# A change to a kernel

A Trainium2 kernel in raw Bass. Each change is traced through the code before it is run; then its result is given, and at the end why.

## The inputs

From the reference program:

~~~python
kernel_name = 'mk_adj_resnorm_d2_adj_r2_647bff'
_drawn_inputs = setup_inputs
def setup_inputs(seed: int=0):
    np.random.seed(seed)
    _w = jnp.asarray
    def _rec_inputs():
        import jax
        import jax.numpy as jnp
        _gk = jax.random.key(seed)
        x = -0.0002928 + 1 * jax.random.normal(jax.random.fold_in(_gk, 1), (2048, 512), jnp.float32)
        _w = (1.0 + jnp.arange(2048, dtype=jnp.float32)) ** (-0.5)
        _w = _w / _w.mean()
        _pij = jnp.clip(0.0078125 * _w[:, None] * _w[None, :], 0.0, 1.0)
        _a = jax.random.uniform(jax.random.fold_in(_gk, 2), (2048, 2048)) < _pij
        _af = _a.astype(jnp.float32)
        adj = _af
        return (x, adj)
    x, adj = _rec_inputs()
    def _L0_gnn_setup():
        import jax, jax.numpy as jnp
        import numpy as np
        N = 2048
        D_IN = 512
        H = 16
        DH = D_IN // H
        ALPHA = 0.2
        MASK_VAL = -65500.0
        key = jax.random.key(seed)
        ks = jax.random.split(key, 7)
        x = jax.random.normal(ks[0], (N, D_IN), dtype=jnp.float32)
        adj = jax.random.randint(ks[1], (N, N), 0, 2).astype(jnp.float32)
        s = 1.0 / np.sqrt(D_IN)
        W_seq = jax.random.normal(ks[2], (D_IN, D_IN), dtype=jnp.float32) * s
        a1 = jax.random.normal(ks[3], (DH,), dtype=jnp.float32) / np.sqrt(DH)
        a2 = jax.random.normal(ks[4], (DH,), dtype=jnp.float32) / np.sqrt(DH)
        W_out = jax.random.normal(ks[5], (D_IN, D_IN), dtype=jnp.float32) * s
        b_out = jax.random.normal(ks[6], (D_IN,), dtype=jnp.float32) * 0.01
        return {'x': x, 'adj': adj, 'W_seq': W_seq, 'a1': a1, 'a2': a2, 'W_out': W_out, 'b_out': b_out}
    _L0_gnn_all = _L0_gnn_setup()
    _L0_gnn_in = {k: v for k, v in _L0_gnn_all.items() if k in ('W_seq', 'a1', 'a2', 'W_out', 'b_out')}
    del _L0_gnn_all
    def _L1_gnn_setup():
        import jax, jax.numpy as jnp
        import numpy as np
        N = 4096
        D = 512
        def adjacent_mat(adj):
            adj = adj + jnp.eye(adj.shape[0], dtype=adj.dtype)
            deg = jnp.sum(adj, axis=1)
            dinv = jnp.where(deg > 0, deg ** (-0.5), 0.0).astype(adj.dtype)
            return dinv[:, None] * adj * dinv[None, :]
        key = jax.random.key(seed)
        k1, k2 = jax.random.split(key)
        x = jax.random.normal(k1, (N, D), dtype=jnp.float32)
        Coefficient2 = 1e-08 * jnp.ones((N, N), dtype=jnp.float32)
        A = jax.random.uniform(k2, (N, N), dtype=jnp.float32)
        return {'x': x, 'Coefficient2': Coefficient2, 'A': A}
    _L1_gnn_all = _L1_gnn_setup()
    _L1_gnn_in = {k: v for k, v in _L1_gnn_all.items() if k in ()}
    del _L1_gnn_all
    return {'x': x, 'adj': adj, 'L0_gnn_W_seq': _L0_gnn_in['W_seq'], 'L0_gnn_a1': _L0_gnn_in['a1'], 'L0_gnn_a2': _L0_gnn_in['a2'], 'L0_gnn_W_out': _L0_gnn_in['W_out'], 'L0_gnn_b_out': _L0_gnn_in['b_out']}
def setup_inputs(seed=0):
    import zlib
    import numpy as np
    out = dict(_drawn_inputs(seed))
    spreads = {}
    factors = {}
    for name, (base, spread) in spreads.items():
        noise = np.random.default_rng([zlib.crc32(name.encode()), seed]).standard_normal(out[name].shape)
        drawn = base * np.exp(spread * noise) if base else spread * noise
        out[name] = jnp.asarray(drawn.astype(out[name].dtype))
    for name, factor in factors.items():
        out[name] = (out[name] * factor).astype(out[name].dtype)
    return out
~~~

## The kernel

This version passes the check below. Parts that the changes do not touch are left out, as marked.

~~~python
import numpy as np
# ... lines 2 to 8 stand in the diff
    N, D = x.shape
    NT = N // P
    H = 16
    DH = D // H
    DV = DH + 1
    KC = D // P
    SLOPE = 0.2
    EPS = 1e-5
    BIG = 2.0 ** 60
    SPLIT = 2.0 ** 11
    UNSPLIT = 1.0 / SPLIT
    TOP = 2.0 ** 14
# ... lines 21 to 34 stand in the diff
        def sb(name, shape, dt):
            return ctx.enter_context(nc.sbuf_tensor(name, shape, dt))
        def sem(name):
            return ctx.enter_context(nc.semaphore(name))
        MT = sb("MT", [P, NT, N], bf16)
        SEQ = sb("SEQ", [P, NT, H, DV], f32)
        X1 = SEQ[:, :, :, :].rearrange("p t h d -> p t (h d)")
        RG = sb("RG", [P, 8192], f32)
        adj_f = RG[:, 0:2 * N].rearrange("p (u n) -> p u n", u=2)
        G = RG[:, :].bitcast(bf16).rearrange("p (s n) -> p s n", s=NG)
# ... lines 45 to 51 stand in the diff
        WS = RZ[:, 4096:6144].rearrange("p (k d) -> p k d", k=KC)
        xs = RZ[:, 6144:7168].rearrange("p (u d) -> p u d", u=2)
        xT = RZ[:, 7168:8192].rearrange("p (u d) -> p u d", u=2)
        WO = RZ[:, 4096:6144].rearrange("p (k d) -> p k d", k=KC)
        wk = RZ[:, 0:4096].rearrange("p (b u d) -> p b u d", b=4, u=2)
        hT, xr, vv, ee = wk[:, 0], wk[:, 1], wk[:, 2], wk[:, 3]
        wk2 = RZ[:, 6144:8192].rearrange("p (b u d) -> p b u d", b=2, u=2)
        rr, v2x = wk2[:, 0], wk2[:, 1]
        PNB = 2 * NT * 6 * DV
        RP = sb("RP", [P, 3 * NT * P], f32)
        assert PNB // 2 + NT * 5 * DV <= 3 * NT * P
        PN = RP[:, 0:PNB // 2].bitcast(f16).rearrange("p (u t c d) -> p u t c d", u=2, t=NT, c=6)
        o = PNB // 2
        T = RP[:, o:o + NT * 2 * DV].rearrange("p (t e d) -> p t e d", t=NT, e=2)
        o += NT * 2 * DV
        V2 = RP[:, o:o + NT * 2 * DV].rearrange("p (t e d) -> p t e d", t=NT, e=2)
        o += NT * 2 * DV
# ... lines 69 to 74 stand in the diff
        HC = W5[:, 2:4, :]
        s1T = W5[0:H, :, :].rearrange("p k d -> p (k d)")
        lw, yw = W5[:, 0:2, :], W5[:, 2:4, :]
        idf = sb("idf", [P, P], f32)
        idb = sb("idb", [P, P], bf16)
        id2 = sb("id2", [P, P], bf16)
        mone = sb("mone", [P, 1], f32)
        ones = sb("ones", [P, NT], bf16)
# ... lines 83 to 93 stand in the diff
        EMP = sb("EMP", [P, NT], f32)
        DINV = sb("DINV", [P, NT], f32)
        DSX = sb("DSX", [P, NT], f32)
        DSZ = sb("DSZ", [P, NT], f32)
        DSL = sb("DSL", [P, NT], f32)
        NEr = sb("NEr", [NT, P], bf16)
        RD = sb("RD", [P, NT], f32)
        AV = sb("AV", [P, 2, DH], f32)
        WA = sb("WA", [P, KC, 2 * H], f32)
        bst = sb("bst", [P, 2, 6], f32)
        mv = sb("mv", [P, 2, 2], f32)
        vps = sb("vps", [P, 2], f32)
        rstd = sb("rstd", [P, 2], f32)
        mhalf = sb("mhalf", [P, NT], f32)
        RMAX = bass.bass_isa.ReduceOp.max
        pb = [ctx.enter_context(nc.psum_tensor(f"bank{i}", [P, 512], f32)) for i in range(8)]
        consts = sem("consts")
        wseq_in = sem("wseq_in")
        a_in = sem("a_in")
        x_in = [sem(f"x_in{u}") for u in range(2)]
        adj_in = [sem(f"adj_in{u}") for u in range(2)]
        xT_ps = sem("xT_ps")
        xT_sb = sem("xT_sb")
# ... lines 117 to 119 left out
        seq_sb = sem("seq_sb")
        s_sb = sem("s_sb")
        adjb_done = sem("adjb_done")
        mask_done = sem("mask_done")
        col_ps = sem("col_ps")
        mtA_ps = sem("mtA_ps")
        mtB_ps = sem("mtB_ps")
        mtA_sb = sem("mtA_sb")
        mtB_sb = sem("mtB_sb")
# ... lines 129 to 135 stand in the diff
        s1T_sb = sem("s1T_sb")
        s1_stored = sem("s1_stored")
        texp_in = sem("texp_in")
        texp_out = sem("texp_out")
        tabs_done = sem("tabs_done")
        ne_sb = sem("ne_sb")
# ... lines 142 to 148 left out
        pn_ready = sem("pn_ready")
        z_ready = sem("z_ready")
        g_ready = sem("g_ready")
        g_used = sem("g_used")
        lo_out = sem("lo_out")
        bank_free = sem("bank_free")
# ... lines 155 to 157 left out
        deg_done = sem("deg_done")
# ... lines 159 to 190 left out
        class Steps:
            def __init__(self, s):
                self.s, self.n, self.made = s, 0, 0
            def mark(self, ins):
                ins.then_inc(self.s, 1)
                self.n = self.n + 1
                self.made = self.made + 1
            def wait(self, eng):
                eng.wait_ge(self.s, self.n)
            def enter(self, i, start, per):
                self.base, self.start, self.per, self.made = self.n, start, per, 0
                self.n = i * per + (self.base - start * per)
            def leave(self, end):
                assert self.made == self.per
                self.n = self.base + (end - self.start) * self.per
        block = ctx.enter_context(nc.Block())
        DS = bass.ds
        def sums(b, n):
# ... lines 209 to 231 stand in the diff
            sp.dma_start(nonempty_row.rearrange("(t p) -> t p", p=P), NEr[:, :]).then_inc(ne_stored, 16)
            sp.wait_ge(s1_stored, 16)
# ... lines 234 to 249 stand in the diff
            sp.dma_start(BB, b_out.rearrange("(o d) -> o d", o=1).broadcast_to([P, D])).then_inc(bb_in, 16)
            def load_xr(t, u):
                sp.dma_start(xr[:, u, :], x[DS(t * P, P), :]).then_inc(xr_in[u], 16)
            def load_ap(t, u):
                sp.dma_start(APN[:, u, :, :],
                             adj.rearrange("(t p) i -> p t i", p=P)[:, :, DS(t * P, P)]).then_inc(ap_in[u], 16)
            sp.wait_ge(g_ready, H * NT)
            for u in range(2):
                load_xr(u, u)
            sp.wait_ge(g_used, H * NT + NG)
            sp.wait_ge(hid_done, H)
            for u in range(2):
                load_ap(u, u)
            with sp.Fori(1, NT // 2) as p:
                for u in range(2):
                    t = p * 2 + u
                    sp.wait_ge(var_done, t - 1)
                    load_xr(t, u)
            with sp.Fori(1, NT // 2) as p:
                for u in range(2):
                    t = p * 2 + u
                    sp.wait_ge(s2_done, t - 1)
                    load_ap(t, u)
            with sp.Fori(0, NT // 2) as p:
                for u in range(2):
                    t = p * 2 + u
                    sp.wait_ge(out_ready, t + 1)
                    sp.dma_start(out[DS(t * P, P), :], yw[:, u, :]).then_inc(out_st[u], 16)
            for u in range(2):
                sp.wait_ge(out_st[u], 16 * (NT // 2))
        @block.gpsimd
        def _(gp):
            own = Steps(pool)
            own.mark(gp.memset(idf[:, :], 0.0))
            own.mark(gp.memset(idb[:, :], 0.0))
            own.mark(gp.memset(id2[:, :], 0.0))
            own.mark(gp.memset(mone[:, :], -1.0))
# ... lines 287 to 299 stand in the diff
                if not first:
                    gp.wait_ge(g_used, h * NT + (NG - NT))
# ... lines 302 to 307 stand in the diff
                    gp.tensor_tensor(V2[:, :, e, :], seq_h, w, ALU.mult).then_inc(v2_ready, 1)
            def combine(h, first=False):
                gp.wait_ge(bank_free, h * NB + 2 * NB)
                for e, tab in enumerate((AA, BBT)):
                    w = tab[:, DS(h, 1), :].rearrange("p o t -> p (o t)").unsqueeze(2).broadcast_to([P, NT, DV])
                    own.mark(gp.tensor_tensor(T[:, :, e, :], T[:, :, e, :], w, ALU.mult))
                own.wait(gp)
                if not first:
                    gp.wait_ge(hid_done, h)
                gp.tensor_tensor(ND[:, :, :], T[:, :, 0, :], T[:, :, 1, :], ALU.add).then_inc(comb_ready, 1)
# ... lines 318 to 320 left out
            gp.wait_ge(deg_done, 1)
            gp.tensor_tensor(DINV[:, :], DINV[:, :], mhalf[:, :], ALU.pow).then_inc(pow_done, 1)
# ... lines 323 to 335 left out
            def rstd_of(t, u, ready, done):
                gp.wait_ge(ready, t + 1)
                gp.tensor_tensor(rstd[:, u:u + 1], vps[:, u:u + 1], mhalf[:, 0:1], ALU.pow).then_inc(done, 1)
            def x_minus_1(t, u):
                gp.wait_ge(xr_in[u], (t - u) * 8 + 16)
                gp.tensor_tensor(xr[:, u, :], xr[:, u, :], mone[:, :].broadcast_to([P, D]), ALU.add).then_inc(xm_done, 1)
# ... lines 342 to 346 left out
            own.wait(gp)
            own.mark(gp.tensor_tensor(S2P[:, 0, :, :], APN[:, 0, :, :], MT[:, :, 0:P], ALU.add))
            own.wait(gp)
            gp.tensor_tensor(S2P[:, 0, 0, :], S2P[:, 0, 0, :], id2[:, :], ALU.add).then_inc(s2_done, 1)
            rstd_of(0, 0, var_done, rstd_done)
            rstd_of(1, 1, var_done, rstd_done)
            with gp.Fori(1, NT // 2) as p:
                for u in range(2):
                    x_minus_1(p * 2 + u, u)
                    rstd_of(p * 2 + u, u, var_done, rstd_done)
            with gp.Fori(0, NT // 2) as p:
                for u in range(2):
                    rstd_of(p * 2 + u, u, var2_done, rstd2_done)
# ... lines 360 to 366 stand in the diff
                    last = tr(pb[u][:, k * P:(k + 1) * P], xs[:, u, k * P:(k + 1) * P], idf[:, :])
                last.then_inc(xT_ps, 1)
            def seq_product(t, u, bank_used=True, bank4_used=True, wa=False):
                pe.wait_ge(xT_sb, t + 1)
# ... lines 371 to 377 stand in the diff
                if bank4_used:
                    pe.wait_ge(s_sb, t)
                for k in range(KC):
                    last = mm(pb[4][:, 0:2 * H], xT[:, u, k * P:(k + 1) * P], WA[:, k, :], start=(k == 0), stop=(k == KC - 1))
                last.then_inc(s_ps, 1)
            def mask_tiles(t, u, banks_used=True):
                pe.wait_ge(adjb_done, t + 1)
                for j in range(NT):
                    last = mm(pb[7][:, j:j + 1], adj_b[:, u, j * P:(j + 1) * P], ones[:, 0:1], start=False, stop=True,
                              skip_group_check=True)
                last.then_inc(col_ps, 1)
                pe.wait_ge(mask_done, t + 1)
# ... lines 390 to 395 stand in the diff
                        last = tr(bk[:, jj * P:(jj + 1) * P], mask_b[:, u, j * P:(j + 1) * P], idb[:, :])
                    last.then_inc(ps, 1)
# ... lines 398 to 403 stand in the diff
            seq_product(1, 1, False)
            x_transpose(2, 0)
            mask_tiles(1, 1)
            with pe.Fori(1, NT // 2 - 1) as p:
                for u in range(2):
# ... lines 409 to 418 left out
            pe.wait_ge(seq_sb, NT)
            for t in range(NT):
                last = tr(pb[t // 4][0:H, (t % 4) * P:(t % 4 + 1) * P], S1[:, :, t], idf[:, :])
                if t % 4 == 3:
                    last.then_inc(s1T_ps, 1)
            tr(pb[4][0:NT, 0:P], EMP[:, :], idf[:, :]).then_inc(ne_ps, 1)
            pe.wait_ge(s1T_sb, KC)
            pe.wait_ge(ne_sb, 1)
# ... lines 427 to 450 stand in the diff
                for k in range(KC):
                    last = tr(pb[u][:, k * P:(k + 1) * P], HC[:, u, k * P:(k + 1) * P], idf[:, :])
                last.then_inc(hT_ps, 1)
            def out_product(t, u, bank_used=True):
                pe.wait_ge(hT_sb, t + 1)
                if bank_used:
                    pe.wait_ge(v_added, t - 1)
                for k in range(KC):
                    last = mm(pb[2 + u][:, :], hT[:, u, k * P:(k + 1) * P], WO[:, k, :], start=(k == 0), stop=(k == KC - 1))
                last.then_inc(o_ps, 1)
# ... lines 461 to 478 left out
            def product(t, u, free, free_at, ready, moving, done, each=None):
# ... lines 480 to 482 left out
                for j in range(NT):
                    if each is not None:
                        pe.wait_ge(each, j + 1)
                    for l in range(2):
                        last = mm(pb[4 + 2 * u + l][:, :], S2P[:, u, j, :], moving[:, l, j, :],
                                  start=(j == 0), stop=(j == NT - 1))
                last.then_inc(done, 1)
# ... lines 490 to 497 left out
            with pe.Fori(1, NT // 2) as p:
# ... lines 499 to 502 left out
        def _(sc):
            A = nc.scalar.activation
            def cast_adj(t, u, fresh=False):
                sc.wait_ge(adj_in[u], (t - u) * 8 + 16)
                if not fresh:
                    sc.wait_ge(col_ps, t - 1)
                    sc.wait_ge(mask_done, t - 1)
# ... lines 510 to 517 stand in the diff
            cast_adj(0, 0, True)
            cast_adj(1, 1, True)
            evacuate(0, 0)
            with sc.Fori(1, NT // 2) as p:
                for u in range(2):
                    cast_adj(p * 2 + u, u)
                    evacuate(p * 2 + (u - 1), 1 - u)
            evacuate(NT - 1, 1)
            for k in range(KC):
                sc.wait_ge(s1T_ps, k + 1)
                A(s1T[:, k * 512:(k + 1) * 512], pb[k][0:H, :], ACT.Copy, scale=-BIG).then_inc(s1T_sb, 1)
            sc.wait_ge(texp_in, 1)
            A(FF, EE, ACT.Exp, scale=SLOPE).then_inc(act, 1)
            A(AA, AA, ACT.Exp, scale=1.0 - SLOPE).then_inc(act, 1)
            A(BBT, BBT, ACT.Exp, scale=SLOPE - 1.0).then_inc(act, 1)
            sc.wait_ge(act, 3)
            A(EE, EE, ACT.Exp).then_inc(texp_out, 1)
            def low_sums(h, first=False):
                sc.wait_ge(g_used, h * NT + (NT + NG))
                if not first:
                    sc.wait_ge(comb_ready, h)
                for b in range(NB):
                    n = min(IB, NT - b * IB)
                    A(T[:, b * IB:b * IB + n, :, :], sums(b, n)[:, :, :, 1, :], ACT.Copy, scale=UNSPLIT).then_inc(lo_out, 1)
# ... lines 542 to 548 stand in the diff
                    if j in ACTZ:
                        n = ACTZ.index(j)
                        if n >= NZ:
                            sc.wait_ge(g_ready, h * NT + (ACTZ[n - NZ] + 1))
# ... lines 553 to 572 stand in the diff
                if not fresh:
                    sc.wait_ge(o_ps, t - 1)
                A(hT[:, u, :], pb[u][:, :], ACT.Copy).then_inc(hT_sb, 1)
            def copy_hid(t, u, fresh=False):
                if not fresh:
                    sc.wait_ge(hT_ps, t - 1)
                A(HC[:, u, :].rearrange("p (h d) -> p h d", d=DH),
                  SEQ[:, DS(t, 1), :, 0:DH].rearrange("p o h d -> p (o h) d"), ACT.Copy).then_inc(hc_done, 1)
            def elu_exp(t, u):
                sc.wait_ge(v_added, t + 1)
                A(ee[:, u, :], vv[:, u, :], ACT.Exp).then_inc(ex_done, 1)
            def high_x(t, u):
                sc.wait_ge(v2x_done, t + 1)
                A(XH[:, 0, DS(t, 1), :].rearrange("p o d -> p (o d)"), v2x[:, u, :], ACT.Copy, scale=UNSPLIT).then_inc(xh_done, 1)
            sc.wait_ge(g_ready, H * NT)
            sc.wait_ge(hid_done, H)
            sc.wait_ge(g_used, H * NT + NG)
            copy_hid(0, 0, True)
            copy_hid(1, 1, True)
            move_hT(0, 0, True)
            copy_hid(2, 0)
            move_hT(1, 1, True)
            def first_layer(t, u, n=None):
                if n is None or n < NT - 1:
# ... lines 597 to 612 stand in the diff
                if not fresh:
                    sc.wait_ge(yv_done, t - 1)
                A(lw[:, u, :], pb[5 + 2 * u][:, :], ACT.Copy, scale=DSL[:, DS(t, 1)]).then_inc(yl_done, 1)
            def high_z(t, u):
                sc.wait_ge(yv_done, t + 1)
                A(ZH[:, 0, DS(t, 1), :].rearrange("p o d -> p (o d)"), yw[:, u, :], ACT.Copy, scale=UNSPLIT).then_inc(zh_done, 1)
            sc.wait_ge(xl_done, NT)
# ... lines 620 to 622 left out
            with sc.Fori(1, NT // 2) as p:
# ... lines 624 to 626 left out
            def low_o(t, u, free, free_at):
                sc.wait_ge(o2_ps, t + 1)
                sc.wait_ge(free, free_at)
                A(lw[:, u, :], pb[5 + 2 * u][:, :], ACT.Copy, scale=UNSPLIT / ZS).then_inc(ol_done, 1)
            for u in range(2):
                low_o(u, u, yv_done, NT)
            with sc.Fori(1, NT // 2) as p:
                for u in range(2):
                    low_o(p * 2 + u, u, ov_done, p * 2 + (u - 1))
        @block.vector
        def _(ve):
            V = nc.vector
# ... lines 639 to 644 stand in the diff
                own.wait(ve)
# ... lines 646 to 655 stand in the diff
                own.mark(V.tensor_scalar(EMP[:, DS(t, 1)], RS[:, u:u + 1], 0.0, None, ALU.is_equal))
                V.tensor_copy(ROW[:, DS(t, 1)], RS[:, u:u + 1]).then_inc(row_done, 1)
                own.wait(ve)
                if not fresh:
                    ve.wait_ge(mtB_ps, t - 1)
                V.tensor_scalar(mask_b[:, u, :], adj_b[:, u, :], EMP[:, DS(t, 1)], None, ALU.max).then_inc(mask_done, 1)
                ve.wait_ge(s_ps, t + 1)
                V.tensor_copy(TAB[:, 0:2, :, DS(t, 1)].rearrange("p e h o -> p e (h o)"),
# ... lines 664 to 673 stand in the diff
            move_xT(0, 0, True)
# ... lines 675 to 690 stand in the diff
            ve.wait_ge(row_done, NT)
            own.mark(V.tensor_tensor(ROW[:, :], pb[7][:, 0:NT], ROW[:, :], ALU.add))
            own.wait(ve)
# ... lines 694 to 702 stand in the diff
            own.mark(V.tensor_scalar(BBT, AA, 0.0, None, ALU.max))
            own.wait(ve)
            own.mark(V.tensor_scalar(AA, AA, 0.0, None, ALU.min))
            own.wait(ve)
            V.tensor_scalar(S2, S2, BIG, None, ALU.mult).then_inc(texp_in, 1)
            own.mark(V.tensor_copy(SEQ[:, :, :, DH], VM[:, :].unsqueeze(1).broadcast_to([P, NT, H])))
            own.mark(V.reciprocal(RV[:, :], VM[:, :]))
            own.wait(ve)
            own.mark(V.tensor_scalar(RV[:, :], RV[:, :], TOP * SPLIT, None, ALU.mult))
            own.wait(ve)
            rvb = RV[:, :].unsqueeze(2).broadcast_to([P, H, NT])
# ... lines 714 to 716 left out
            own.wait(ve)
            V.memset(RD[:, :], 1.0).then_inc(tabs_done, 1)
            def low_operands(h, u):
# ... lines 720 to 722 left out
                own.wait(ve)
                V.tensor_scalar(PN[:, u, :, 2:4, :].rearrange("p t c d -> p t (c d)"),
                                PN[:, u, :, 4:6, :].rearrange("p t c d -> p t (c d)"), -1.0, None, ALU.mult).then_inc(pn_ready, 1)
            def high_sums(h):
                for b in range(NB):
                    n = min(IB, NT - b * IB)
                    ve.wait_ge(lo_out, h * NB + (b + 1))
                    V.tensor_tensor(T[:, b * IB:b * IB + n, :, :], sums(b, n)[:, :, :, 0, :], T[:, b * IB:b * IB + n, :, :],
                                    ALU.add).then_inc(bank_free, 1)
            def hidden_head(h):
                ve.wait_ge(comb_ready, h + 1)
                own.mark(V.reciprocal(RD[:, :], ND[:, :, DH]))
                own.wait(ve)
                V.scalar_tensor_tensor(SEQ[:, :, DS(h, 1), 0:DH].rearrange("p t o d -> p t (o d)"), ND[:, :, 0:DH],
                                       VM[:, DS(h, 1)], RD[:, :].unsqueeze(2).broadcast_to([P, NT, DH]),
                                       ALU.mult, ALU.mult).then_inc(hid_done, 1)
            def att_head(h, u, first=False, last=False):
                ve.wait_ge(s1b_in[u], (h - u) * 8 + 16)
                ve.wait_ge(kb_ready, h + 1)
                for j in range(NT):
                    s = (u * NT + j) % NG
                    ve.wait_ge(g_used, h * NT + (j + 1))
                    if j in ACTZ:
                        n = ACTZ.index(j)
                        ve.wait_ge(z_ready, h * NV + (n + 1))
                        V.tensor_tensor(G[:, s, :], Z[:, (u * NV + n) % NZ, :], MT[:, j, :], ALU.min).then_inc(g_ready, 1)
                    else:
                        V.scalar_tensor_tensor(G[:, s, :], S1B[:, u, :], KB[:, u, j:j + 1], MT[:, j, :],
                                               ALU.is_lt, ALU.mult).then_inc(g_ready, 1)
                    if j == AT_SUMS and not first:
                        high_sums(h - 1)
                    if j == AT_LOW and not last:
                        low_operands(h + 1, 1 - u)
                    if j == AT_HID and not first:
                        hidden_head(h - 1)
# ... lines 758 to 809 left out
            def first_layer(t, u, n=None):
                if n is None or n < NT:
                    add_bias(t, u)
                if n is None or 3 <= n:
                    low_x(t - 3, 1 - u)
                def before():
                    if n is None or 2 <= n < NT + 2:
                        normalise(t - 2, u)
                if n is None or 1 <= n <= NT:
                    elu_and_add(t - 1, 1 - u, before)
                else:
                    before()
# ... lines 822 to 874 left out
            def o_sum(t, u, between, fresh=False):
# ... lines 876 to 879 left out
                own.wait(ve)
                V.tensor_tensor(yw[:, u, :], yw[:, u, :], X1[:, DS(t, 1), 0:D].rearrange("p o d -> p (o d)"), ALU.add).then_inc(ov_done, 1)
                ve.wait_ge(ov_done, t + 1)
                norm_stats(yw[:, u, :], u, var2_done, between)
            def o_norm(t, u):
                ve.wait_ge(rstd2_done, t + 1)
                V.tensor_scalar(yw[:, u, :], yw[:, u, :], mv[:, u, 0:1], rstd[:, u:u + 1], ALU.subtract, ALU.mult).then_inc(out_ready, 1)
# ... lines 887 to 901 left out
def kernel(**inputs):
    import numpy as _np
    import concourse.bacc as _bacc
    from concourse import mybir as _mybir
    from concourse.bass_utils import run_bass_kernel_spmd as _run
    nc = _bacc.Bacc("TRN2", target_bir_lowering=False, num_devices=1)
    arrays, args = {}, []
    for name in _INS:
        a = _np.ascontiguousarray(inputs[name])
        arrays[f"in_{name}_dram"] = a
        args.append(nc.dram_tensor(f"in_{name}_dram", a.shape, _mybir.dt.from_np(a.dtype), kind="ExternalInput").ap())
    for i, (shape, dtype) in enumerate(_OUTS):
        dt = _mybir.dt.from_np(_np.dtype(dtype))
# ... lines 915 to 920 stand in the diff
~~~

## The check

Each version is built for the chip and then run in the instruction-level simulator with its race detector on. The run must end, and the outputs must be finite and agree with the reference within bounds. A version can fail by a data race, a semaphore race, a deadlock, NaN or inf, wrong values, a read of memory that it has not written, or a refusal by the build. The simulator fills memory that was never written with NaN and refuses most reads of bytes that still belong to an earlier tile.

## Change 1, to the kernel above

~~~diff
--- before.py
+++ after.py
@@ -2,7 +2,7 @@
 import concourse.bass as bass
 from concourse import mybir
 from contextlib import ExitStack
-def gat_then_normalised_adjacency(nc, x, adj, w_seq, a1, a2, w_out, b_out, out, s1_rows, nonempty_row):
+def gat_then_normalised_adjacency(nc, x, adj, w_seq, a1, a2, w_out, b_out, out, s1_rows, nonempty_row, xt_tiles):
     f32, bf16, f16 = mybir.dt.float32, mybir.dt.bfloat16, mybir.dt.float16
     ALU, ACT, AX = mybir.AluOpType, mybir.ActivationFunctionType, mybir.AxisListType
     P = 128
@@ -21,14 +21,19 @@
     XS = 2.0 ** 9
     ZS = 2.0 ** 4
     NG = 8
-    NZ = 4
+    NZ = 3
+    HP = 4
+    PAIRS = (H - HP) // 2
+    CP = 2 * DH
+    SEQ_AT = (4, 5, 7, 8, 10, 11, 13, 14)
     DIRECT = (3, 7, 11, 15)
     NV = NT - len(DIRECT)
     IB = 3
     NB = -(-NT // IB)
     HALF = NT // 2
+    assert len(SEQ_AT) == HALF
     ACTZ = [j for j in range(NT) if j not in DIRECT]
-    AT_SUMS, AT_HIGH, AT_LOW, AT_HID = 5, 8, 10, 13
+    AT_SEQ, AT_SUMS, AT_HIGH, AT_LOW, AT_HID = 4, 5, 8, 10, 13
     assert (2 * NV) % NZ == 0 and (2 * NT) % NG == 0
     ctx = ExitStack()
     with ctx:
@@ -45,7 +50,8 @@
         XH = RG[:, :].bitcast(f16).rearrange("p (l t d) -> p l t d", l=2, t=NT)
         RZ = sb("RZ", [P, 8192], f32)
         ZH = RZ[:, :].bitcast(f16).rearrange("p (l t d) -> p l t d", l=2, t=NT)
-        Z = RZ[:, 0:4096].bitcast(bf16).rearrange("p (s n) -> p s n", s=NZ)
+        Z = RZ[:, 0:NZ * N // 2].bitcast(bf16).rearrange("p (s n) -> p s n", s=NZ)
+        XT2 = RZ[:, NZ * N // 2:NZ * N // 2 + 2 * D].rearrange("p (u d) -> p u d", u=2)
         S1B = RZ[:, 4096:8192].rearrange("p (u n) -> p u n", u=2)
         adj_b = RZ[:, 0:2048].bitcast(bf16).rearrange("p (u n) -> p u n", u=2)
         mask_b = RZ[:, 2048:4096].bitcast(bf16).rearrange("p (u n) -> p u n", u=2)
@@ -69,6 +75,10 @@
         ND = RP[:, o:o + NT * DV].rearrange("p (t d) -> p t d", t=NT)
         APN = RP[:, 0:2 * NT * P].rearrange("p (u t i) -> p u t i", u=2, t=NT)
         S2P = RP[:, 2 * NT * P:3 * NT * P].bitcast(bf16).rearrange("p (u t i) -> p u t i", u=2, t=NT)
+        WP = sb("WP", [P, KC, CP], f32)
+        WSQ = RG[:, 4096:4096 + KC * D].rearrange("p (k d) -> p k d", k=KC)
+        XSQ = RG[:, 6144:6144 + D]
+        XNt = RG[:, 6144 + D:6144 + D + 2]
         W5 = sb("W5", [P, 4, D], f32)
         WAtmp = W5[:, :, :].rearrange("p k (h d) -> p (k h) d", d=DH)
         BB = W5[:, 0, :]
@@ -83,11 +93,15 @@
         NEB = sb("NEB", [P, N], bf16)
         TAB = sb("TAB", [P, 6, H, NT], f32)
         S1, S2, EE, FF, AA, BBT = (TAB[:, i] for i in range(6))
-        VMT = T[:, :, 0, 0:H]
+        XN = sb("XN", [P, NT], f32)
+        XM = sb("XM", [P, 2], f32)
         VM = sb("VM", [P, H], f32)
-        C2 = sb("C2", [P, H], f32)
+        RMX = sb("RMX", [P, H + 1], f32)
+        C2 = RMX[:, 0:H]
         RV = sb("RV", [P, H], f32)
-        red = sb("red", [P, 2, H], f32)
+        red = sb("red", [P, H + 1], f32)
+        onesf = sb("onesf", [P, P], f32)
+        half = sb("half", [P, H], f32)
         KB = sb("KB", [P, 2, NT], f32)
         RS = sb("RS", [P, 2], f32)
         ROW = sb("ROW", [P, NT], f32)
@@ -129,7 +143,16 @@
         dve = sem("dve_step")
         pool = sem("pool_step")
         act = sem("act_step")
-        vm_done = sem("vm_done")
+        wsq_done = sem("wsq_done")
+        wn_ps = sem("wn_ps")
+        wn_max = sem("wn_max")
+        wn_done = sem("wn_done")
+        xn_done = sem("xn_done")
+        xT_st = [sem(f"xT_st{u}") for u in range(2)]
+        xt2_in = [sem(f"xt2_in{u}") for u in range(2)]
+        wp_in = sem("wp_in")
+        seqp_ps = sem("seqp_ps")
+        seqp_sb = sem("seqp_sb")
         red_done = sem("red_done")
         allred = sem("allred")
         s1T_ps = sem("s1T_ps")
@@ -209,23 +232,31 @@
             return pb[b][:, 0:n * 4 * DV].rearrange("p (i e l d) -> p i e l d", i=n, e=2, l=2)
         @block.sync
         def _(sp):
+            def load_x(t, u):
+                sp.dma_start(xs[:, u, :], x[DS(t * P, P), :]).then_inc(x_in[u], 16)
+            load_x(0, 0)
             sp.dma_start(WS, w_seq.rearrange("(k p) d -> p k d", p=P)).then_inc(wseq_in, 16)
             for i, a in enumerate((a1, a2)):
                 sp.dma_start(AV[:, i, :], a.rearrange("(o d) -> o d", o=1).broadcast_to([P, DH])).then_inc(a_in, 16)
-            def load_x(t, u):
-                sp.dma_start(xs[:, u, :], x[DS(t * P, P), :]).then_inc(x_in[u], 16)
+            load_x(1, 1)
             def load_adj(t, u):
                 sp.dma_start(adj_f[:, u, :], adj[DS(t * P, P), :]).then_inc(adj_in[u], 16)
+            def store_xT(t, u):
+                sp.wait_ge(xT_sb, t + 1)
+                sp.dma_start(xt_tiles[:, DS(t, 1), :].rearrange("p o d -> p (o d)"), xT[:, u, :]).then_inc(xT_st[u], 16)
             for u in range(2):
-                load_x(u, u)
                 load_adj(u, u)
             with sp.Fori(1, NT // 2) as p:
                 for u in range(2):
                     t = p * 2 + u
+                    sp.wait_ge(xn_done, t - 1)
                     sp.wait_ge(xT_ps, t - 1)
                     load_x(t, u)
                     sp.wait_ge(adjb_done, t - 1)
                     load_adj(t, u)
+                    store_xT(t - 2, u)
+            for u in range(2):
+                store_xT(NT - 2 + u, u)
             sp.wait_ge(s1T_sb, KC)
             sp.dma_start(s1_rows[:, :], s1T).then_inc(s1_stored, 16)
             sp.wait_ge(ne_sb, 1)
@@ -234,16 +265,40 @@
             def load_s1(h, u):
                 sp.dma_start(S1B[:, u, :], s1_rows[DS(h, 1), :].broadcast_to([P, N])).then_inc(s1b_in[u], 16)
             sp.wait_ge(s_ps, NT)
+            sp.wait_ge(xn_done, NT)
+            for u in range(2):
+                sp.wait_ge(xT_st[u], 16 * (NT // 2))
             load_s1(0, 0)
             load_s1(1, 1)
             sp.wait_ge(ne_stored, 16)
             sp.dma_start(NEB[:, :], nonempty_row.rearrange("(o n) -> o n", o=1).broadcast_to([P, N])).then_inc(ne_in, 16)
-            with sp.Fori(1, H // 2) as p:
-                for u in range(2):
-                    h = p * 2 + u
-                    sp.wait_ge(z_ready, h * NV - NV)
-                    sp.wait_ge(g_ready, h * NT - NT)
-                    load_s1(h, u)
+            def next_s1(h, u):
+                sp.wait_ge(z_ready, h * NV - NV)
+                sp.wait_ge(g_ready, h * NT - NT)
+                load_s1(h, u)
+            def load_xt2(t):
+                sp.dma_start(XT2[:, t % 2, :], xt_tiles[:, t, :]).then_inc(xt2_in[t % 2], 16)
+            def load_wp(q):
+                sp.dma_start(WP[:, :, :], w_seq.rearrange("(k p) d -> p k d", p=P)[:, :, DS(q * CP, CP)]).then_inc(wp_in, 16)
+            sp.wait_ge(mtA_ps, NT)
+            sp.wait_ge(mtB_ps, NT)
+            load_wp(HP // 2)
+            for t in range(NT):
+                if t >= 2:
+                    sp.wait_ge(seqp_ps, t - 1)
+                load_xt2(t)
+                if t % HALF == HALF - 1:
+                    next_s1(2 + t // HALF, t // HALF)
+            with sp.Fori(1, PAIRS) as p:
+                sp.wait_ge(seqp_ps, p * NT)
+                load_wp(p + HP // 2)
+                for t in range(NT):
+                    sp.wait_ge(seqp_ps, p * NT + (t - 1))
+                    load_xt2(t)
+                    if t % HALF == HALF - 1:
+                        next_s1(p * 2 + (2 + t // HALF), t // HALF)
+            for h in range(2 * PAIRS + 2, H):
+                next_s1(h, h % 2)
             sp.wait_ge(z_ready, (H - 1) * NV)
             sp.wait_ge(g_ready, (H - 1) * NT)
             sp.dma_start(WO, w_out.rearrange("(k p) d -> p k d", p=P)).then_inc(wout_in, 16)
@@ -287,13 +342,18 @@
             gp.memset(ones[:, :], 1.0).then_inc(consts, 1)
             gp.memset(MT[:, 0, 0:P], 0.0).then_inc(consts, 1)
             gp.memset(mhalf[:, :], -0.5).then_inc(consts, 1)
+            own.mark(gp.memset(half[:, :], 0.5))
+            gp.memset(onesf[:, :], 1.0).then_inc(consts, 1)
             own.wait(gp)
             for m, one in ((idf, 1.0), (idb, 1.0), (id2, 2.0)):
                 gp.affine_select(out=m[:, :], in_=m[:, :], compare_op=ALU.not_equal, fill=one, base=0,
                                  pattern=[[-1, P]], channel_multiplier=1).then_inc(consts, 1)
+            gp.wait_ge(wn_max, 1)
+            gp.tensor_tensor(VM[:, :], VM[:, :], half[:, :], ALU.pow).then_inc(wn_done, 1)
             gp.wait_ge(red_done, 2)
-            gp.partition_all_reduce(VM[:, :], red[:, 0, :], P, RMAX).then_inc(allred, 1)
-            gp.partition_all_reduce(C2[:, :], red[:, 1, :], P, RMAX).then_inc(allred, 1)
+            own.mark(gp.partition_all_reduce(RMX[:, :], red[:, :], P, RMAX))
+            own.wait(gp)
+            gp.tensor_tensor(XM[:, 1:2], RMX[:, H:H + 1], half[:, 0:1], ALU.pow).then_inc(allred, 1)
             def prep(h, u, first=False):
                 if not (first and u == 0):
                     gp.wait_ge(pn_ready, h)
@@ -302,6 +362,7 @@
                     gp.wait_ge(z_ready, h * NV - NV)
                     gp.wait_ge(g_ready, h * NT - NT)
                 gp.tensor_copy(KB[:, u, :], S2[:, DS(h, 1), :].rearrange("p o t -> p (o t)")).then_inc(kb_ready, 1)
+                gp.wait_ge(seqp_sb, h + (2 - u))
                 seq_h = SEQ[:, :, DS(h, 1), :].rearrange("p t o d -> p t (o d)")
                 for e, tab in enumerate((EE, FF)):
                     w = tab[:, DS(h, 1), :].rearrange("p o t -> p (o t)").unsqueeze(2).broadcast_to([P, NT, DV])
@@ -360,7 +421,7 @@
         @block.tensor
         def _(pe):
             mm, tr = nc.tensor.matmul, nc.tensor.transpose
-            pe.wait_ge(consts, 6)
+            pe.wait_ge(consts, 7)
             def x_transpose(t, u):
                 pe.wait_ge(x_in[u], (t - u) * 8 + 16)
                 for k in range(KC):
@@ -371,7 +432,7 @@
                 if bank_used:
                     pe.wait_ge(seq_sb, t - 1)
                 for k in range(KC):
-                    last = mm(pb[2 + u][:, :], xT[:, u, k * P:(k + 1) * P], WS[:, k, :], start=(k == 0), stop=(k == KC - 1))
+                    last = mm(pb[2 + u][:, 0:HP * DH], xT[:, u, k * P:(k + 1) * P], WS[:, k, 0:HP * DH], start=(k == 0), stop=(k == KC - 1))
                 last.then_inc(seq_ps, 1)
                 if wa:
                     pe.wait_ge(wa_done, 1)
@@ -390,6 +451,8 @@
                 for half, (ps, evacuated, bank) in enumerate(((mtA_ps, mtA_sb, 5), (mtB_ps, mtB_sb, 6))):
                     if banks_used:
                         pe.wait_ge(evacuated, t)
+                    elif half:
+                        pe.wait_ge(wn_max, 1)
                     bk = pb[bank][:, :].bitcast(bf16)
                     for jj in range(HALF):
                         j = half * HALF + jj
@@ -398,6 +461,10 @@
             mm(pb[7][:, 0:NT], MT[:, 0, 0:P], ones[:, :], start=True, stop=True, skip_group_check=True)
             x_transpose(0, 0)
             pe.wait_ge(wseq_in, 16)
+            pe.wait_ge(wsq_done, 1)
+            for k in range(KC):
+                last = mm(pb[6][:, :], onesf[:, :], WSQ[:, k, :], start=(k == 0), stop=(k == KC - 1))
+            last.then_inc(wn_ps, 1)
             seq_product(0, 0, False, False, wa=True)
             x_transpose(1, 1)
             mask_tiles(0, 0, False)
@@ -427,24 +494,42 @@
             pe.wait_ge(mtA_sb, NT)
             pe.wait_ge(mtB_sb, NT)
             pe.sem_inc(g_used, NG)
-            with pe.Fori(0, H // 2) as p:
-                for u in range(2):
-                    h = p * 2 + u
-                    pe.wait_ge(pn_ready, h + 1)
-                    for j in range(NT):
-                        s = (u * NT + j) % NG
-                        pe.wait_ge(g_ready, h * NT + (j + 1))
-                        for i in range(NT):
-                            bank, c = i // IB, (i % IB) * 4 * DV
-                            if j == 0 and i % IB == 0:
-                                pe.wait_ge(bank_free, h * NB + (bank + 1))
-                            mm(pb[bank][:, c:c + 4 * DV], G[:, s, i * P:(i + 1) * P],
-                               PN[:, u, j, 0:4, :].rearrange("p c d -> p (c d)"),
-                               start=(j == 0 and i % IB == 0), stop=(j == NT - 1), skip_group_check=True)
-                            last = mm(pb[bank][:, c + 2 * DV:c + 4 * DV], MT[:, j, i * P:(i + 1) * P],
-                                      PN[:, u, j, 4:6, :].rearrange("p c d -> p (c d)"),
-                                      start=False, stop=(j == NT - 1), skip_group_check=True)
-                        last.then_inc(g_used, 1)
+            def seq_tile(p, u, n):
+                if n == 0:
+                    pe.wait_ge(seqp_sb, p * 2 + (1 + u))
+                    if u == 0:
+                        pe.wait_ge(wp_in, p * 16 + 16)
+                pe.wait_ge(xt2_in[n % 2], p * (8 * NT) + (16 * (HALF * u + n) // 2 - 8 * (n % 2) + 16))
+                for k in range(KC):
+                    last = mm(pb[6 + u][:, n * CP:(n + 1) * CP], XT2[:, n % 2, k * P:(k + 1) * P], WP[:, k, :],
+                              start=(k == 0), stop=(k == KC - 1))
+                last.then_inc(seqp_ps, 1)
+            def att_head(p, u, seq):
+                h = p * 2 + u
+                pe.wait_ge(pn_ready, h + 1)
+                for j in range(NT):
+                    s = (u * NT + j) % NG
+                    pe.wait_ge(g_ready, h * NT + (j + 1))
+                    for i in range(NT):
+                        bank, c = i // IB, (i % IB) * 4 * DV
+                        if j == 0 and i % IB == 0:
+                            pe.wait_ge(bank_free, h * NB + (bank + 1))
+                        mm(pb[bank][:, c:c + 4 * DV], G[:, s, i * P:(i + 1) * P],
+                           PN[:, u, j, 0:4, :].rearrange("p c d -> p (c d)"),
+                           start=(j == 0 and i % IB == 0), stop=(j == NT - 1), skip_group_check=True)
+                        last = mm(pb[bank][:, c + 2 * DV:c + 4 * DV], MT[:, j, i * P:(i + 1) * P],
+                                  PN[:, u, j, 4:6, :].rearrange("p c d -> p (c d)"),
+                                  start=False, stop=(j == NT - 1), skip_group_check=True)
+                    last.then_inc(g_used, 1)
+                    if seq and j in SEQ_AT:
+                        seq_tile(p, u, SEQ_AT.index(j))
+            pe.wait_ge(deg_done, 1)
+            with pe.Fori(0, PAIRS) as p:
+                for u in range(2):
+                    att_head(p, u, True)
+            with pe.Fori(PAIRS, H // 2) as p:
+                for u in range(2):
+                    att_head(p, u, False)
             pe.wait_ge(hid_done, H)
             pe.wait_ge(wout_in, 16)
             def hid_transpose(t, u):
@@ -510,8 +595,8 @@
                 A(adj_b[:, u, :], adj_f[:, u, :], ACT.Copy, accum_out=RS[:, u:u + 1]).then_inc(adjb_done, 1)
             def evacuate(t, u):
                 sc.wait_ge(seq_ps, t + 1)
-                A(SEQ[:, DS(t, 1), :, 0:DH].rearrange("p o h d -> p (o h) d"),
-                  pb[2 + u][:, :].rearrange("p (h d) -> p h d", d=DH), ACT.Copy).then_inc(seq_sb, 1)
+                A(SEQ[:, DS(t, 1), 0:HP, 0:DH].rearrange("p o h d -> p (o h) d"),
+                  pb[2 + u][:, 0:HP * DH].rearrange("p (h d) -> p h d", d=DH), ACT.Copy).then_inc(seq_sb, 1)
                 sc.wait_ge(mtA_ps, t + 1)
                 A(MT[:, 0:HALF, DS(t * P, P)],
                   pb[5][:, :].bitcast(bf16).rearrange("p (j i) -> p j i", i=P), ACT.Copy).then_inc(mtA_sb, 1)
@@ -542,7 +627,12 @@
             def high_operands(h, u):
                 sc.wait_ge(v2_ready, h * 2 + 2)
                 A(PN[:, u, :, 0:5:4, :], V2[:, :, :, :], ACT.Copy, scale=UNSPLIT).then_inc(hi_ready, 1)
-            def att_head(h, u, lows=2, first=False, last=False):
+            def move_seq(h, u):
+                v = 1 - u
+                sc.wait_ge(seqp_ps, h * HALF)
+                A(SEQ[:, v * HALF:(v + 1) * HALF, DS(h + (2 + u), 2), 0:DH],
+                  pb[6 + v][:, :].rearrange("p (t h d) -> p t h d", t=HALF, h=2), ACT.Copy).then_inc(seqp_sb, 1)
+            def att_head(h, u, lows=2, seq=True, first=False, last=False):
                 sc.wait_ge(s1b_in[u], (h - u) * 8 + 16)
                 sc.wait_ge(kb_ready, h + 1)
                 for j in range(NT):
@@ -553,20 +643,24 @@
                         elif not first:
                             sc.wait_ge(g_ready, h * NT + (ACTZ[n - NZ] + 1 - NT))
                         A(Z[:, (u * NV + n) % NZ, :], S1B[:, u, :], ACT.Relu, bias=KB[:, u, j:j + 1], scale=-1.0).then_inc(z_ready, 1)
+                    if j == AT_SEQ and seq:
+                        move_seq(h, u)
                     if j == AT_SUMS and lows:
                         low_sums(h - 1, first=(lows == 1))
                     if j == AT_HIGH and not last:
                         high_operands(h + 1, 1 - u)
             sc.wait_ge(mtA_ps, NT)
             sc.wait_ge(mtB_ps, NT)
+            sc.wait_ge(seq_sb, NT)
+            sc.sem_inc(seqp_sb, 2)
             high_operands(0, 0)
-            att_head(0, 0, lows=0, first=True)
+            att_head(0, 0, lows=0, seq=False, first=True)
             att_head(1, 1, lows=1)
-            with sc.Fori(1, H // 2 - 1) as p:
+            with sc.Fori(1, PAIRS) as p:
                 for u in range(2):
                     att_head(p * 2 + u, u)
-            att_head(H - 2, 0)
-            att_head(H - 1, 1, last=True)
+            for h in range(2 * PAIRS, H):
+                att_head(h, h % 2, seq=(h == 2 * PAIRS), last=(h == H - 1))
             low_sums(H - 1)
             def move_hT(t, u, fresh=False):
                 sc.wait_ge(hT_ps, t + 1)
@@ -597,16 +691,17 @@
                     move_hT(t + 1, 1 - u)
                 if n is None or n < NT - 2:
                     copy_hid(t + 2, u)
+                if n is None or n >= 3:
+                    high_x(t - 3, 1 - u)
                 if n is None or n < NT:
                     elu_exp(t, u)
-                if n is None or n >= 2:
-                    high_x(t - 2, u)
             elu_exp(0, 0)
-            first_layer(1, 1, 1)
-            with sc.Fori(1, NT // 2 - 1) as p:
+            for t in range(1, 4):
+                first_layer(t, t % 2, t)
+            with sc.Fori(2, NT // 2 - 1) as p:
                 for u in range(2):
                     first_layer(p * 2 + u, u)
-            for t in range(NT - 2, NT + 2):
+            for t in range(NT - 2, NT + 3):
                 first_layer(t, t % 2, t)
             def low_y(t, u, fresh=False):
                 sc.wait_ge(y_ps, t + 1)
@@ -639,6 +734,7 @@
             own = Steps(dve)
             ve.wait_ge(wseq_in, 16)
             ve.wait_ge(a_in, 32)
+            V.tensor_tensor(WSQ, WS, WS, ALU.mult).then_inc(wsq_done, 1)
             ws_v = WS.rearrange("p k (h d) -> p (k h) d", d=DH)
             for i in range(2):
                 own.mark(V.tensor_tensor(WAtmp, ws_v, AV[:, i, :].unsqueeze(1).broadcast_to([P, KC * H, DH]), ALU.mult))
@@ -646,10 +742,13 @@
                 own.mark(V.tensor_reduce(WA[:, :, i * H:(i + 1) * H], WAtmp, AX.X, ALU.add))
                 own.wait(ve)
             V.memset(KB[:, :, :], 0.0).then_inc(wa_done, 1)
+            ve.wait_ge(wn_ps, 1)
+            V.tensor_reduce(VM[:, :], pb[6][:, :].rearrange("p (h d) -> p h d", d=DH), AX.X, ALU.max).then_inc(wn_max, 1)
             def move_xT(t, u, fresh=False):
                 ve.wait_ge(xT_ps, t + 1)
                 if not fresh:
                     ve.wait_ge(s_ps, t - 1)
+                    ve.wait_ge(xT_st[u], (t - u) * 8)
                 V.tensor_copy(xT[:, u, :], pb[u][:, :]).then_inc(xT_sb, 1)
             def prologue_tile(t, u, fresh=False, more=True, more_fresh=False):
                 ve.wait_ge(adjb_done, t + 1)
@@ -664,10 +763,10 @@
                               pb[4][:, 0:2 * H].rearrange("p (e h) -> p e h", e=2)).then_inc(s_sb, 1)
                 if more:
                     move_xT(t + 1, 1 - u, more_fresh)
-                ve.wait_ge(seq_sb, t + 1)
-                V.tensor_reduce(VMT[:, DS(t, 1), :].rearrange("p o h -> p (o h)"),
-                                SEQ[:, DS(t, 1), :, 0:DH].rearrange("p o h d -> p (o h) d"), AX.X, ALU.max,
-                                apply_absolute_value=True).then_inc(vm_done, 1)
+                own.mark(V.tensor_tensor_reduce(out=XSQ, in0=xs[:, u, :], in1=xs[:, u, :], scale=1.0, scalar=0.0,
+                                                op0=ALU.mult, op1=ALU.add, accum_out=XNt[:, u:u + 1]))
+                own.wait(ve)
+                V.tensor_copy(XN[:, DS(t, 1)], XNt[:, u:u + 1]).then_inc(xn_done, 1)
                 ve.wait_ge(mtB_ps, t + 1)
                 V.tensor_copy(MT[:, HALF:NT, DS(t * P, P)],
                               pb[6][:, :].bitcast(bf16).rearrange("p (j i) -> p j i", i=P)).then_inc(mtB_sb, 1)
@@ -675,16 +774,16 @@
             prologue_tile(0, 0, fresh=True, more_fresh=True)
             prologue_tile(1, 1, fresh=True)
             with ve.Fori(1, NT // 2 - 1) as p:
-                own.enter(p, 1, 2)
+                own.enter(p, 1, 4)
                 for u in range(2):
                     prologue_tile(p * 2 + u, u)
                 own.leave(NT // 2 - 1)
             prologue_tile(NT - 2, 0)
             prologue_tile(NT - 1, 1, more=False)
-            ve.wait_ge(vm_done, NT)
-            V.tensor_reduce(red[:, 0, :], VMT.rearrange("p t h -> p h t"), AX.X, ALU.max).then_inc(red_done, 1)
+            ve.wait_ge(xn_done, NT)
+            V.tensor_reduce(red[:, H:H + 1], XN[:, :], AX.X, ALU.max).then_inc(red_done, 1)
             ve.wait_ge(s_sb, NT)
-            V.tensor_reduce(red[:, 1, :], S2, AX.X, ALU.max).then_inc(red_done, 1)
+            V.tensor_reduce(red[:, 0:H], S2, AX.X, ALU.max).then_inc(red_done, 1)
             ve.wait_ge(ne_ps, 1)
             V.tensor_scalar(NEr[:, :], pb[4][0:NT, 0:P], -1.0, 1.0, ALU.mult, ALU.add).then_inc(ne_sb, 1)
             ve.wait_ge(col_ps, NT)
@@ -694,9 +793,10 @@
             own.mark(V.tensor_scalar(ROW[:, :], ROW[:, :], 0.5, 1.0, ALU.mult, ALU.add))
             own.wait(ve)
             V.tensor_scalar(DINV[:, :], ROW[:, :], 1e-30, None, ALU.max).then_inc(deg_done, 1)
-            ve.wait_ge(allred, 2)
-            c2b = C2[:, :].unsqueeze(2).broadcast_to([P, H, NT])
-            own.mark(V.tensor_scalar(VM[:, :], VM[:, :], 1e-30, None, ALU.max))
+            ve.wait_ge(allred, 1)
+            ve.wait_ge(wn_done, 1)
+            c2b = C2.unsqueeze(2).broadcast_to([P, H, NT])
+            own.mark(V.tensor_scalar(VM[:, :], VM[:, :], XM[:, 1:2], 1e-30, ALU.mult, ALU.max))
             own.mark(V.tensor_tensor(EE, S2, c2b, ALU.subtract))
             own.mark(V.tensor_tensor(AA, S1, c2b, ALU.add))
             own.wait(ve)
@@ -915,6 +1015,7 @@
         args.append(nc.dram_tensor(f"out_{i}_dram", shape, dt, kind="ExternalOutput").ap())
     args.append(nc.dram_tensor("s1_rows_dram", (16, 2048), _mybir.dt.float32, kind="Internal").ap())
     args.append(nc.dram_tensor("nonempty_dram", (2048,), _mybir.dt.bfloat16, kind="Internal").ap())
+    args.append(nc.dram_tensor("xt_tiles_dram", (128, 16, 512), _mybir.dt.float32, kind="Internal").ap())
     gat_then_normalised_adjacency(nc, *args)
     r = _run(nc, [arrays], core_ids=[0])
     return r.results[0]["out_0_dram"]
~~~

### Trace

1. The diff in order.
 - Signature and tail: a new Internal DRAM tensor `xt_tiles`.
 - Constants: `NZ` goes 4→3; `HP=4`, `PAIRS=6`, `CP=64`, `SEQ_AT` and `AT_SEQ` are new.
 - Views: `Z` shrinks, `XT2` sits behind it in RZ, and `WSQ`, `XSQ`, `XNt` lie in RG. New tensors are `WP`, `XN`, `XM`, `RMX`, `onesf`, `half`.
 - Semaphores: `wsq_done`, `wn_*`, `xn_done`, `xT_st`, `xt2_in`, `wp_in`, `seqp_ps`, `seqp_sb`; `vm_done` goes.
 - SP: x loads reordered, `store_xT` added, then `load_xt2`/`load_wp` interleaved with `next_s1`.
 - Pool: extra memsets, two pows, one merged all-reduce, and `gp.wait_ge(seqp_sb, h + (2 - u))` in `prep`.
 - PE: `consts` 7, the prologue product narrowed to 4 heads, a `WSQ` product in bank 6, and `seq_tile` in banks 6 and 7.
 - ACT: narrowed `evacuate`, `move_seq`, `sem_inc(seqp_sb, 2)`, `high_x` shifted to `t - 3`.
 - DVE: `WSQ`, row norms of x, and the bound rebuilt.

2. Does SBUF still hold everything? Bytes per partition: MT 65536, SEQ 33792, RG 32768, RZ 32768, RP 24576, W5 8192, identities 1024, NEB 4096, TAB 6144 make 208896. The small tensors, with WP 1024, onesf 512 and WA 512, add about 3724, giving 212620. The Trainium skill puts the usable size at about 208 KiB, which is 212992. Rounding the small tensors to 32 bytes adds roughly 212, for 212832. It fits narrowly.

3. Do the new views overlap live data? `Z` takes RZ words 0:3072 and `XT2` 3072:4096, which was `mask_b[:, 1]`. SP waits `mtA_ps, NT` and `mtB_ps, NT` before the first `load_xt2`, so the mask reads have ended. `WSQ` is RG 4096:6144 and `XSQ` begins at 6144, clear of `adj_f` at 0:4096. `G` covers all of these, but DVE's first `G` write waits `g_used` 1, which PE supplies by `pe.sem_inc(g_used, NG)` long after the norm product.

4. Is `NZ=3` consistent on ACT? The slot is `(u * 12 + n) % 3 = n % 3`. The previous user is n−3, in the same head or at `ACTZ[9 + n]` of the previous one. For n=0 the index −3 names entry 9. The `g_ready` values therefore match.

5. Can the xT store loop stall? `move_xT(2, 0)` needs `xT_st[0] >= 16`, the store of tile 0. SP issues it in trip t=2 after `xn_done` 1, `xT_ps` 1 and `adjb_done` 1, all of which come from tile 0. For t=3, `move_xT(3)` runs in `prologue_tile(2)`, and SP's trip t=3 needs `xn_done` 2 from tile 1, already past. The last pair is stored after the loop, and S1B waits `xT_st` at 128. This loop drains.

6. Are the marks right? Each `prologue_tile` now marks `EMP` and the tensor-tensor reduction, so two tiles make 4, as `own.enter(p, 1, 4)` states. `consts` gains one increment from `onesf`: 4 memsets plus 3 selects give 7.

7. Banks 6 and 7. The norm product in bank 6 is read under `wn_ps`, and `mask_tiles(0)` waits `wn_max` before its bank 6 transposes. Bank 7 column sums are read before `deg_done`, which PE awaits. Both are ordered.

8. `seqp_sb` increments. ACT executes `sc.wait_ge(seq_sb, NT)` and `sc.sem_inc(seqp_sb, 2)`, giving 2. Each `move_seq` adds 1. `att_head(0, ..., seq=False)` makes none. Heads 1 to 11 make one each, and head 12 makes one because `seq=(h == 2 * PAIRS)`. That is 12 moves, for a final value of 14. The semaphore is new, so no unchanged line can add to it.

9. Do PE's waits fit? `p * 2 + (1 + u)` gives 1 and 2 at p=0, both met by the seed. At p=1, u=0 it gives 3, the first move, which empties bank 6. At p=5, u=1 it gives 12. These are consistent with a seed of 2.

10. Do Pool's waits fit? `prep(h, u)` waits `h + (2 - u)`. Head 0 needs 2 and head 1 needs 1+1=2, both met by the seed. Head 2 needs 4. Head 4 needs 6, head 14 needs 16 and head 15 needs 16. The data for head 2 came from the prologue, since `HP=4`, yet the wait asks for two moves.

11. When can 4 be reached? `move_seq(1, 1)` at j=4 of head 1 raises the count to 3 and `move_seq(2, 0)` at j=4 of head 2 raises it to 4. `move_seq(1, 1)` itself needs `seqp_ps` 8, which PE makes in head 0.

12. Does ACT reach head 2 without Pool? In `att_head(1)`, j=8 is `AT_HIGH`, and it runs `high_operands(2, 0)`, whose wait is `v2_ready >= 2 * 2 + 2 = 6`. Each `prep` makes two `v2_ready` increments after its `seqp_sb` wait: 4 from heads 0 and 1, and 6 only after `prep(2)`. `prep(2)` stands at `seqp_sb >= 4` with the count at 3. ACT stands in head 1 and cannot issue `move_seq(2, 0)`. Each waits on the other.

13. Could the left-out `prep` calls escape this? `prep` selects `S2`, `SEQ` and the tables by `h`, and ACT needs `kb_ready` and `v2_ready` per head. Whatever their order, heads 14 and 15 need 16 while only 14 increments exist. u is the parity slot, 0 or 1, so the right side cannot fall enough. The stall does not depend on timing.

14. Remaining places. The x bound uses squared row sums and squared column sums, then powers of one half: a valid larger bound for `VM`. `high_x` moves by one trip with its range extended to `NT + 2`. Neither is met before the stall.

15. Weighing: no unordered access was found before head 1, and the space sum is tight but closes. The circular wait between `prep(2)` on Pool and `high_operands(2, 0)` on ACT occurs on every schedule, and PE and DVE then starve behind it. The forecast is a deadlock.

Verdict before the run: it deadlocks (chance of passing: 3 in 100).

### Result

The version deadlocked.

~~~text
DeadlockException: Deadlock detected!
simulate(): machine quiescent with 52 timeline(s) still parked — deadlock:
  core 0 I-166: parked on SemWait { wait: SyncWait { sync_type: semaphore, id: 134, ant_name: Some("seqp_ps"), wait_mode: sem_ge_imm, wait_value: Some(13), wait_reg: None }, receive_overhead_ns: 0 }
  core 0 I-2062: parked on SemWait { wait: SyncWait { sync_type: semaphore, id: 155, ant_name: Some("g_ready"), wait_mode: sem_ge_reg, wait_value: None, wait_reg: Some("PE_tmp_2059") }, receive_overhead_ns: 29 }
~~~

## Trying a fix

Step 12 found it. The cut message, two of 52 parked lines, shows its wake: `seqp_ps` 13 is SP's `t - 1` at t=14, PE's `g_ready` wait names no value. `prep` must count only its own head's moves: seed for heads 0 to 3, then `h - u`.

~~~diff
--- before.py
+++ after.py
@@ -363,5 +363,5 @@
                     gp.wait_ge(g_ready, h * NT - NT)
                 gp.tensor_copy(KB[:, u, :], S2[:, DS(h, 1), :].rearrange("p o t -> p (o t)")).then_inc(kb_ready, 1)
-                gp.wait_ge(seqp_sb, h + (2 - u))
+                gp.wait_ge(seqp_sb, 2 if first else h - u)
                 seq_h = SEQ[:, :, DS(h, 1), :].rearrange("p t o d -> p t (o d)")
                 for e, tab in enumerate((EE, FF)):
~~~

Heads 2 and 3 now need the seed of 2; heads 4 and 5 need 4, the two moves that fill them; heads 14 and 15 need 14, the final count. `prep(4)` already waits for head 2's `g_ready`, after `move_seq(2, 0)`, so no new stall is visible. Heads 0 and 1 likely carry `first` and keep the seed wait. The risk is a fault in code that the deadlock hid, such as a race or the tight bound on values. Chance of passing: 80 in 100.

The patched version passed the check.

The run confirms that the deadlock is gone and that outputs, races and space pass; it was not run on a chip. The patch cures the fault and adds no order beyond need: heads 2 and 3 ask for the seed of 2, later heads for their own two moves. No part of the change is given up. That heads 0 and 1 carry `first` remains a guess at left-out calls.

## Why change 1 failed

The rule is in `move_seq`: `DS(h + (2 + u), 2)` makes `move_seq(1, 1)` and `move_seq(2, 0)` fill heads 4 and 5, so a count of 4, seed included, is enough for them. Before the change `evacuate` wrote every head in the prologue, so no head depended on a later move. A chip would hang too (not run): the Trainium skill's page on debugging hangs names unsatisfiable waits as a cause.

The trace in hindsight. The forecast was right, and by the real cause. Steps 10 to 12 decided it, and step 13's total of 16 asked against 14 made also recounts correctly.

Step 14 is false where it says "Neither is met before the stall": DVE computes the new `VM` bound before `tabs_done`, ahead of head 0; only the `high_x` shift lies after the stall. Its "squared row sums and squared column sums" are to be read as sums of squares: `XNt` accumulates `xs` times `xs`, and the product with `onesf` adds up `WSQ`, which is `WS` times `WS`.

The left-out `prep` calls in step 13 do not matter to the cycle. The first result already settles that the build accepted the kernel, so the narrow space sum of step 2 held. The patched version keeps the other new lines, so `store_xT`, the use of banks 6 and 7 and the `NZ` of 3 passed the check together with them.

To carry over. When a new semaphore gates a per-head consumer, tabulate the count it asks for at each head against the increments the producer can have made by then, including heads whose data came from an earlier phase, and follow what the producer itself waits on.
